# A change to a kernel

A Trainium2 kernel in raw Bass. Each change is traced through the code before it is run; then its result is given, and at the end why.

## The inputs

The reference program's inputs, by name, type and shape:

~~~text
x: float32 [32, 256, 256]
ctx_1024: float32 [32, 77, 256]
mask_1xSxS2_ff0: float32 [1, 256, 77]
g_xattn: float32 [2]
g_ffn: float32 [2]
L0_xattn_kernel_q: float32 [1, 1, 256, 256]
L0_xattn_kernel_k: float32 [1, 1, 256, 256]
L0_xattn_kernel_v: float32 [1, 1, 256, 256]
L0_xattn_bias_q: float32 [256]
L0_xattn_bias_k: float32 [256]
L0_xattn_bias_v: float32 [256]
L0_ffn_k0: bool [512, 1024]
L0_ffn_k1: bool [1024, 1024]
L0_ffn_k2: bool [1024, 256]
L0_ffn_s0: float32 []
L0_ffn_s1: float32 []
L0_ffn_s2: float32 []
L1_xattn_Wq: float32 [256, 256]
L1_xattn_Wkv: float32 [32, 256]
L1_xattn_Wc: float32 [256, 256]
L1_ffn_gate_w: float32 [256, 64]
L1_ffn_shared_gate_w: float32 [256, 1]
L1_ffn_shared_gate_up_w: float32 [256, 1024]
L1_ffn_shared_down_w: float32 [512, 256]
L1_ffn_expert_gate_up_w: float32 [64, 256, 256]
L1_ffn_expert_down_w: float32 [64, 128, 256]
~~~

## The kernel

This version passes the check below. Parts that the changes do not touch are left out, as marked.

~~~python
from contextlib import ExitStack
import numpy as np
import concourse.bass as bass
from concourse import mybir
F32 = mybir.dt.float32
F16 = mybir.dt.float16
BF16 = mybir.dt.bfloat16
I32 = mybir.dt.int32
U32 = mybir.dt.uint32
U8 = mybir.dt.uint8
ALU = mybir.AluOpType
ACT = mybir.ActivationFunctionType
AX = mybir.AxisListType.X
P = 128
NB, S, D = 32, 256, 256
S2 = 77
T2, C2 = S // P, D // P
F = 1024
FK = F // P
H, DH = 16, 16
# ... lines 21 to 23 left out
E, IE, IS, CAP, TOPK = 64, 128, 512, 128, 8
SK = IS // P
NT = NB * S
XR = D + E
EPS = 1e-5
WS = 64.0
HS = 1.0 / 32
NEG = -1e30
GUESS = float(0x5F3759DF - (2 ** 23 + 2 ** 31) // 2)
def w(eng, sem, value):
    if isinstance(value, int) and value <= 0:
        return
    eng.wait_ge(sem, value)
class Many:
    def __init__(self, sem, per):
        self.sem, self.per = sem, per
    def nth(self, j, b):
        return b * self.per + j + 1
class Steps:
    def __init__(self, eng, sem, per):
        self.eng, self.sem, self.per = eng, sem, per
    def start(self, b):
        self.base, self.k = b * self.per, 0
    def did(self, ins):
        ins.then_inc(self.sem, 1)
        self.k += 1
        assert self.k <= self.per
    def wait(self):
        self.eng.wait_ge(self.sem, self.base + self.k)
    def end(self):
        assert self.k == self.per, (self.k, self.per)
def build(nc, x, ctxT, maskT, g_xattn, g_ffn, wq0, wk0, wv0, bq0, bk0, bv0, k0, k1, k2, s0, s1, s2,
          wqT1, wkvT1, wcT1, gates_w, sgu_w, sdown_w, egu_w, edown_w, out, xrows, table):
    es = ExitStack()
    with es:
        def sb(name, shape, dt=F32):
            return es.enter_context(nc.sbuf_tensor(name, shape, dt))
        def sem(name):
            return es.enter_context(nc.semaphore(name))
        def sems(name, n):
            return [sem(f"{name}{i}") for i in range(n)]
        def many(name, per):
            return Many(sem(name), per)
        bank = [es.enter_context(nc.psum_tensor(f"bank{i}", [P, 512], F32)) for i in range(2)]
        ps_lg = es.enter_context(nc.psum_tensor("ps_lg", [P, 2, 512], F32))
        ps_pt0 = es.enter_context(nc.psum_tensor("ps_pt0", [P, 512], F32))
        ps_m = es.enter_context(nc.psum_tensor("ps_m", [P, 512], F32))
        ps_tr = es.enter_context(nc.psum_tensor("ps_tr", [P, 512], F32))
        ps_yo = es.enter_context(nc.psum_tensor("ps_yo", [P, 512], F32))
        ps_pt = [ps_pt0, ps_yo]
        def two(ap):
            return ap[:, :].rearrange("p (a n) -> p a n", a=2)
# ... lines 76 to 87 left out
        G0X, F0, G1X, G1F = (sc[:, i:i + 1] for i in range(4))
# ... lines 89 to 106 left out
        dn_h, dn_l = sb("dn_h", [P, SK, D], F16), sb("dn_l", [P, SK, D], F16)
# ... lines 108 to 113 left out
        x0 = sb("x0", [P, T2, D])
        ctx = sb("ctx", [P, C2, S2])
        ctx_h, ctx_l = sb("ctx_h", [P, C2, P], F16), sb("ctx_l", [P, C2, P], F16)
# ... lines 117 to 129 stand in the diff
        v32r = sb("v32r", [S2, D])
        vp32 = sb("vp32", [S2, DH])
        kr32 = sb("kr32", [P, S2])
        s32 = sb("s32", [S2, S])
# ... lines 134 to 139 stand in the diff
        cx_h, cx_l = sb("cx_h", [P, C2, S2], F16), sb("cx_l", [P, C2, S2], F16)
        kr_h, kr_l = sb("kr_h", [P, S2], F16), sb("kr_l", [P, S2], F16)
# ... lines 142 to 159 left out
        x3 = sb("x3", [P, T2, D])
# ... lines 161 to 163 left out
        ac = sb("ac", [P, SK, S])
        ac_h, ac_l = sb("ac_h", [P, SK, S], F16), sb("ac_l", [P, SK, S], F16)
# ... lines 166 to 198 left out
        consts2 = sem("consts2")
# ... lines 200 to 205 left out
        table_dma = sem("table_dma")
        x_in, ctx_in = sem("x_in"), sem("ctx_in")
# ... lines 208 to 213 stand in the diff
        l0_rdy, l0_hi, l0_lo = (many(n, FK // 2) for n in ("l0_rdy", "l0_hi", "l0_lo"))
        l1_rdy, l1_hi, l1_lo = (many(n, FK // 2) for n in ("l1_rdy", "l1_hi", "l1_lo"))
        l2_rdy, x2_ok = sem("l2_rdy"), sem("x2_ok")
# ... lines 217 to 221 left out
        cnt_rdy, mrow_ok, vc_ok = sem("cnt_rdy"), sem("mrow_ok"), sem("vc_ok")
        lg_rdy, z_ok, p_ok = (many(n, 4) for n in ("lg_rdy", "z_ok", "p_ok"))
        pt_rdy, pt_hi_ok, pt_lo_ok = (many(n, 8) for n in ("pt_rdy", "pt_hi_ok", "pt_lo_ok"))
        av_rdy, av_ev = many("av_rdy", 4), many("av_ev", 4)
        av_dve, mx_dve = sem("av_dve"), sem("mx_dve")
        wc_rdy, x3_ok = sem("wc_rdy"), sem("x3_ok")
# ... lines 228 to 234 stand in the diff
        e_gu, e_th, e_ac, e_ach, e_acl = (sems(n, 2) for n in ("e_gu", "e_th", "e_ac", "e_ach", "e_acl"))
        e_dn, e_y, e_dve, e_wh = (sems(n, 2) for n in ("e_dn", "e_y", "e_dve", "e_wh"))
# ... lines 237 to 257 left out
        def _(sp):
# ... lines 259 to 262 left out
            sp.dma_start(bqk[:, 0, :], bq0).then_inc(small_dma, 16)
            sp.dma_start(bqk[:, 1, :], bk0).then_inc(small_dma, 16)
            sp.dma_start(mT[:, :], maskT).then_inc(small_dma, 16)
            sp.wait_ge(consts, 1)
            sp.dma_start(table.rearrange("(p n) o -> p (n o)", p=P), sent[:, :]).then_inc(table_dma, 16)
            for i, (src, _, _) in enumerate(splits):
                w(sp, setup_lo, i)
                sp.dma_start(staged(src), src).then_inc(setup_dma, 16)
            for i, (src, c, n) in enumerate(bools):
# ... lines 272 to 280 stand in the diff
                sp.wait_ge(ch_ok, b + 1)
                sp.wait_ge(ln_nm[3], b + 1)
                sp.dma_start(xrows[bass.ds(b * S, S)].rearrange("(t p) n -> p t n", p=P), xr[:, :, :]).then_inc(xr_out, 16)
# ... lines 284 to 299 stand in the diff
            store_x4(NB - 1)
            store_rows(NB - 1)
            sp.wait_ge(scattered, 16 * T2 * TOPK * NB)
            def load_expert(par, i):
                e = 2 * i + par
                w(sp, e_out[par], 16 * i)
                sp.dma_start(eid[par][:, :], table[bass.ds(e * CAP, CAP)]).then_inc(e_id[par], 16)
                w(sp, e_split[par], i)
                sp.dma_start(ew[par][:, 0:2, :], egu_w[bass.ds(e, 1)].rearrange("o (c p) n -> p (o c) n", p=P)).then_inc(e_w[par], 16)
# ... lines 309 to 317 left out
        def _(pool):
# ... lines 319 to 338 left out
            g.iota(ebase[:, :], pattern=[[-CAP, E]], base=NT, channel_multiplier=0,
                   allow_small_or_imprecise_dtypes=True).then_inc(consts2, 1)
            g.iota(tokf[:, :], pattern=[[P, T2]], base=-S, channel_multiplier=1,
                   allow_small_or_imprecise_dtypes=True).then_inc(consts2, 1)
            g.memset(ones16[:, :], 1.0).then_inc(consts2, 1)
            g.memset(epsc[:, :], EPS).then_inc(consts2, 1)
            g.memset(carry[:, :], 0.0).then_inc(consts2, 1)
            g.memset(ctx_h[:, :, :], 0.0).then_inc(consts2, 1)
            g.memset(ctx_l[:, :, :], 0.0).then_inc(consts2, 1)
            for par in range(2):
# ... lines 349 to 355 stand in the diff
                return g.tensor_tensor(pool_pad[:, site:site + 1], epsc[:, :], epsc[:, :], ALU.mult)
            def split_ctx(b):
# ... lines 358 to 360 left out
                plain(0)
                g.tensor_copy(ctx_h[:, :, 0:S2], ctx[:, :, :]).then_inc(ctx_hi, 1)
                pool.wait_ge(ctx_hi, b + 1)
                g.tensor_tensor(ctx_l[:, :, 0:S2], ctx[:, :, :], ctx_h[:, :, 0:S2], ALU.subtract).then_inc(ctx_split, 1)
# ... lines 365 to 370 left out
            def take_keys(b):
# ... lines 372 to 379 left out
                g.tensor_tensor(kr_l[:, :], kr32[:, :], kr_h[:, :], ALU.subtract).then_inc(handoff, 1)
# ... lines 381 to 384 left out
            def scatter(b):
# ... lines 386 to 398 stand in the diff
                    split_ctx(n + 1)
# ... lines 400 to 412 stand in the diff
            pool.wait_ge(xr_out, 16 * NB)
            pool.wait_ge(x4_out, 16 * NB)
            def gather(par, i):
                pool.wait_ge(e_id[par], 16 * i + 16)
                w(pool, e_y[par], i)
                if not isinstance(i, int):
                    plain(3 + par).then_inc(pad_ok, 1)
# ... lines 420 to 448 left out
        def _(act):
# ... lines 450 to 452 left out
            for i, (src, hi, lo) in enumerate(splits):
                act.wait_ge(setup_dma, 16 * (i + 1))
                if hi is None:
                    for h in range(HC):
                        last = a.activation(wkr_h[:, :, h * DH:(h + 1) * DH], staged(src), ACT.Copy, scale=WS)
                    last.then_inc(setup_hi, 1)
                else:
# ... lines 460 to 466 stand in the diff
            def tr_high(i, b, dst):
                act.wait_ge(tr_rdy[i], b + 1)
                a.activation(dst[:, :, :], two(ps_tr), ACT.Copy).then_inc(tr_hi[i], 1)
            def a_kv(b):
                act.wait_ge(kv_rdy, b + 1)
                w(act, s_rdy, b)
                w(act, handoff, b)
                for c in range(C2):
                    a.activation(kp32[:, c, :], ps_lg[:, 0, c * P:(c + 1) * P], ACT.Relu, bias=bqk[:, 1, c:c + 1], scale=1 / WS)
                a.activation(kr32[:, :], ps_lg[:, 0, 2 * P:2 * P + S2], ACT.Copy, scale=1 / WS).then_inc(kp_ev, 1)
            def a_vals(b):
                act.wait_ge(v_ev, b + 1)
                a.activation(vp32[:, :], ps_pt0[0:S2, D:VN], ACT.Copy, scale=1 / WS).then_inc(vp_ev, 1)
                w(act, sv_rdy, b)
                a.activation(v32r[:, :], v32[:, :], ACT.Relu).then_inc(vr_ev, 1)
            def a_q(b):
                act.wait_ge(q_rdy, b + 1)
                for c in range(C2):
                    ins = a.activation(q32[:, c, :], ps_lg[:, 1, c * S:(c + 1) * S], ACT.Relu, bias=bqk[:, 0, c:c + 1], scale=1 / WS)
                ins.then_inc(q_ev, 1)
            def a_s(b):
                act.wait_ge(s_rdy, b + 1)
                w(act, l_ok, b)
                a.activation(s32[:, :], ps_lg[0:S2, 0, 0:S], ACT.Relu, scale=1 / 16.0).then_inc(s_ev, 1)
            def a_sv(b):
                act.wait_ge(sv_rdy, b + 1)
                w(act, x1_ok, b)
                a.activation(o32[:, :, :], ps_lg[:, 1, :].rearrange("p (t n) -> p t n", t=T2), ACT.Relu).then_inc(sv_ev, 1)
            def b_l0(j, b):
                act.wait_ge(l0_rdy.sem, l0_rdy.nth(j, b))
                a.activation(h0_h[:, 2 * j:2 * j + 2, :], two(bank[j % 2]), ACT.Relu).then_inc(l0_hi.sem, 1)
            def b_l1(j, b):
                act.wait_ge(l1_rdy.sem, l1_rdy.nth(j, b))
                w(act, l2_rdy, b)
                a.activation(h1_h[:, 2 * j:2 * j + 2, :], two(bank[j % 2]), ACT.Relu).then_inc(l1_hi.sem, 1)
            def c_qp(b):
                act.wait_ge(qp_rdy, b + 1)
                a.activation(qp_h[:, :, :], two(ps_m), ACT.Copy, scale=1 / WS).then_inc(qp_hi, 1)
# ... lines 505 to 522 left out
            def d_gu(j, b):
# ... lines 524 to 547 stand in the diff
                        c_pt(2 * r + 1, c)
                        if r < 3:
# ... lines 550 to 607 stand in the diff
                w(act, e_dn[par], i)
                a.activation(ew_h[par][:, :, :], ew[par][:, :, :], ACT.Copy, scale=WS).then_inc(e_wh[par], 1)
                act.wait_ge(e_tr[par], i + 1)
                a.activation(eg_h[par][:, :, :], ps_tr[:, 0:D].rearrange("p (c n) -> p c n", c=C2), ACT.Copy).then_inc(e_trh[par], 1)
# ... lines 612 to 614 left out
                a.activation(ea_h[par][:, :], eac[par][:, :], ACT.Copy).then_inc(e_ach[par], 1)
# ... lines 616 to 621 left out
        def _(pe):
            mm = nc.tensor.matmul
            def three(out_, parts, start=True, stop=True):
                seq = [(sh, mh) for sh, sl, mh, ml in parts] + [(sh, ml) for sh, sl, mh, ml in parts] \
                    + [(sl, mh) for sh, sl, mh, ml in parts]
                for i, (s_, m_) in enumerate(seq):
                    ins = mm(out_, s_, m_, start=(start and i == 0), stop=(stop and i == len(seq) - 1))
                return ins
            def transposes(i, b, src):
                pe.wait_ge(ln_nm[i], b + 1)
                for t in range(T2):
                    for c in range(C2):
                        ins = nc.tensor.transpose(two(ps_tr)[:, c, t * P:(t + 1) * P], src[:, t, c * P:(c + 1) * P], ident[:, :])
                ins.then_inc(tr_rdy[i], 1)
            def a_kv(b):
# ... lines 637 to 642 left out
            def a_vals(b):
                three(ps_pt0[:, 0:VN],
                      [(ctx_h[:, c, :], ctx_l[:, c, :], wv_h[:, c, :], wv_l[:, c, :]) for c in range(C2)]).then_inc(v_rdy, 1)
# ... lines 646 to 650 left out
            def a_q(b):
                pe.wait_ge(tr_lo[0], b + 1)
                feature_major(ps_lg[:, 1, :].rearrange("p (a n) -> p a n", a=2), wq_h, wq_l, xt_h[0], xt_l[0]).then_inc(q_rdy, 1)
            def a_s(b):
                pe.wait_ge(kp_ev, b + 1)
                pe.wait_ge(q_ev, b + 1)
                for c in range(C2):
                    ins = mm(ps_lg[:, 0, 0:S], kp32[:, c, :], q32[:, c, :], start=(c == 0), stop=(c == C2 - 1))
                ins.then_inc(s_rdy, 1)
            def a_sv(b):
                pe.wait_ge(l_ok, b + 1)
                pe.wait_ge(vr_ev, b + 1)
                for t in range(T2):
                    ins = mm(ps_lg[:, 1, t * D:(t + 1) * D], l32[:, t * P:(t + 1) * P], v32r[:, :], start=True, stop=True)
                ins.then_inc(sv_rdy, 1)
# ... lines 666 to 701 left out
            def c_qp(b):
                pe.wait_ge(tr_lo[2], b + 1)
                feature_major(two(ps_m), wp_h, wp_l, xt_h[2], xt_l[2]).then_inc(qp_rdy, 1)
# ... lines 705 to 755 left out
            def c_att(b):
                pe.wait_ge(av_ev.sem, av_ev.nth(3, b))
                for t in range(T2):
                    for c in range(C2):
                        ins = nc.tensor.transpose(two(ps_tr)[:, c, t * P:(t + 1) * P], att[:, t, c * P:(c + 1) * P], ident[:, :])
                ins.then_inc(tr_rdy[4], 1)
            def token_major(dst, xh, xl, wh, wl, kk):
                for t in range(T2):
                    tt = slice(t * P, (t + 1) * P)
                    ins = three(dst[:, t, :], [(xh[:, c, tt], xl[:, c, tt], wh[:, c, :], wl[:, c, :]) for c in range(kk)])
                return ins
# ... lines 767 to 774 left out
            def d_gu(j, b):
# ... lines 776 to 784 left out
            def d_cp(b):
# ... lines 786 to 791 left out
                for t in range(T2):
# ... lines 793 to 892 stand in the diff
            first(None, None, 0, None)
            second(None, None, 0)
            first(0, None, 1, None)
            second(0, None, 1)
# ... lines 897 to 910 stand in the diff
            pe.wait_ge(gu_ac.sem, gu_ac.nth(3, NB - 1))
            def expert(par, i):
# ... lines 913 to 927 left out
                three(ps_lg[:, par, 0:D], [(ea_h[par][:, :], ea_l[par][:, :], ew_h[par][:, 2, :], ew_l[par][:, 2, :])]).then_inc(e_dn[par], 1)
            expert(0, 0)
            expert(1, 0)
            with pe.Fori(1, E // 2) as i:
                expert(0, i)
                expert(1, i)
# ... lines 934 to 940 stand in the diff
            rch = Steps(dve, rt_dve, 11)
            dve.wait_ge(small_dma, 16 * 9)
            dve.wait_ge(gates_tanh, 1)
            setup = Steps(dve, setup_dve, 14)
            setup.start(0)
            def do(ins):
                setup.did(ins)
# ... lines 948 to 964 left out
            for i, (src, hi, lo) in enumerate(splits):
                dve.wait_ge(setup_hi, i + 1)
                if hi is None:
                    for h in range(HC):
                        hs = slice(h * DH, (h + 1) * DH)
                        last = v.scalar_tensor_tensor(wkr_l[:, :, hs], staged(src), WS, wkr_h[:, :, hs], ALU.mult, ALU.subtract)
# ... lines 971 to 988 left out
            def ln_stats(g, k, *srcs):
                ch = ln_chain[g]
                ch.start(k)
                for place, src, made, used in srcs:
                    w(dve, *used)
                    dve.wait_ge(*made)
                    for t in range(T2):
                        last = v.bn_stats(stats[g][:, place * T2 + t, :], src[:, t, :])
                ch.did(last)
                ch.wait()
                plain(8 + g)
                for place, *_ in srcs:
# ... lines 1001 to 1038 stand in the diff
            def a_v(b):
                dve.wait_ge(v_rdy, b + 1)
                w(dve, vr_ev, b)
                v.scalar_tensor_tensor(v32[:, :], ps_pt0[0:S2, 0:D], 1 / WS, bv[0:S2, :], ALU.mult, ALU.add).then_inc(v_ev, 1)
            def a_l(b):
                dve.wait_ge(s_ev, b + 1)
                w(dve, sv_rdy, b)
# ... lines 1046 to 1052 stand in the diff
                dve.wait_ge(hi.sem, hi.nth(j, b))
                v.scalar_tensor_tensor(hl[:, 2 * j:2 * j + 2, :], two(bank[j % 2]), 0.0, hh[:, 2 * j:2 * j + 2, :],
                                       ALU.max, ALU.subtract).then_inc(lo.sem, 1)
            def b_l0(j, b):
                b_lo(l0_hi, l0_lo, h0_h, h0_l, j, b)
            def b_l1(j, b):
# ... lines 1059 to 1067 stand in the diff
            def c_argmax(b):
                dve.wait_ge(am_rdy, b + 1)
                cch.start(b)
                plain(1)
                for t in range(T2):
                    last = v.max(am8[:, t, :], ps_tr[:, t * S2:(t + 1) * S2])
                cch.did(last)
                cch.wait()
                plain(2)
                for t in range(T2):
                    last = v.max_index(ami[:, t, :], am8[:, t, :], ps_tr[:, t * S2:(t + 1) * S2])
# ... lines 1079 to 1082 left out
                for t in range(T2):
                    last = v.tensor_scalar(hot[:, t, :], iota_k[:, :], amf[:, t:t + 1], None, ALU.is_equal)
# ... lines 1085 to 1136 left out
            def d_choose(b):
# ... lines 1138 to 1140 left out
                for t in range(T2):
                    last = v.max(e8[:, t, :], ex[:, t, :])
# ... lines 1143 to 1145 left out
                for t in range(T2):
                    last = v.match_replace(erp[:, t, :], e8[:, t, :], ex[:, t, :], -1.0)
# ... lines 1148 to 1154 left out
                for t in range(T2):
                    last = v.scalar_tensor_tensor(xr[:, t, D:XR], ex[:, t, :], er8[:, t:t + 1], chosen[:, t, :], ALU.mult, ALU.mult)
                last.then_inc(ch_ok, 1)
            def d_slots(b):
# ... lines 1159 to 1169 left out
                plain(6)
                for t in range(T2):
                    last = v.max(v8[:, t, :], val[:, t, :])
                rch.did(last)
                rch.did(v.tensor_scalar(tokf[:, :], tokf[:, :], float(S), None, ALU.add))
                rch.wait()
                v.tensor_copy(toki[:, :], tokf[:, :]).then_inc(tok_ok, 1)
                v.tensor_scalar(slot[:, :, :], v8[:, :, :], -1.0, float(NT), ALU.mult, ALU.add).then_inc(slots_ok, 1)
# ... lines 1178 to 1192 stand in the diff
                v.tensor_scalar(sgc[:, :], sgt[:, :], 1.0, G1F, ALU.add, ALU.mult).then_inc(sg_ok, 1)
                dve.wait_ge(sg_ok, b + 1)
                for t in range(T2):
                    last = v.scalar_tensor_tensor(x4[:, t, :], two(ps_yo)[:, t, :], sgc[:, t:t + 1], x3[:, t, :], ALU.mult, ALU.add)
# ... lines 1197 to 1222 stand in the diff
                        c_pt(2 * r + 1, c)
                        if r < 3:
                            c_max(r + 1, c)
                    if n is not None and r == 1:
                        b_l1(2, n)
                    if c is not None:
# ... lines 1229 to 1284 stand in the diff
                v.scalar_tensor_tensor(ew_l[par][:, :, :], ew[par][:, :, :], WS, ew_h[par][:, :, :], ALU.mult, ALU.subtract).then_inc(e_split[par], 1)
                dve.wait_ge(e_trh[par], i + 1)
                v.tensor_tensor(eg_l[par][:, :, :], ps_tr[:, 0:D].rearrange("p (c n) -> p c n", c=C2), eg_h[par][:, :, :],
                                ALU.subtract).then_inc(e_trl[par], 1)
                v.tensor_scalar(ewt[par][:, :], xg[par][:, bass.ds(D + 2 * i + par, 1)], sc[:, 7:8], None, ALU.mult)
                dve.wait_ge(e_th[par], i + 1)
                v.scalar_tensor_tensor(ega[par][:, :], eth[par][:, :], 1.0, bank[par][:, 0:P], ALU.add, ALU.mult).then_inc(e_dve[par], 1)
# ... lines 1292 to 1303 left out
def kernel(**inputs):
# ... lines 1305 to 1323 left out
    for name, v in f.items():
        v = np.ascontiguousarray(v)
        arrays[f"in_{name}"] = v
        args.append(nc.dram_tensor(f"in_{name}", v.shape, mybir.dt.from_np(v.dtype), kind="ExternalInput").ap())
# ... lines 1328 to 1333 left out
~~~

## The check

Each version is built for the chip and then run in the instruction-level simulator with its race detector on. The run must end, and the outputs must be finite and agree with the reference within bounds. A version can fail by a data race, a semaphore race, a deadlock, NaN or inf, wrong values, a read of memory that it has not written, or a refusal by the build. The simulator fills memory that was never written with NaN and refuses most reads of bytes that still belong to an earlier tile.

## Change 1, to the kernel above

~~~diff
--- before.py
+++ after.py
@@ -117,13 +117,13 @@
         xn = [sb(f"xn{i}", [P, T2, D]) for i in range(3)]
         xt_h = [sb(f"xt{i}_h", [P, C2, S], F16) for i in range(4)]
         xt_l = [sb(f"xt{i}_l", [P, C2, S], F16) for i in range(4)]
-        LN_SIZE = (1, 2, 1)
+        LN_SIZE = (2, 1, 1)
         stats = [sb(f"stats{g}", [P, T2 * k, 6]) for g, k in enumerate(LN_SIZE)]
         mv = [sb(f"mv{g}", [P, T2 * k, 2]) for g, k in enumerate(LN_SIZE)]
-        nt = [sb(f"nt{g}", [P, 3, T2 * k]) for g, k in enumerate(LN_SIZE)]
+        nt = [sb(f"nt{g}", [P, 2, T2 * k]) for g, k in enumerate(LN_SIZE)]
         rs_g = [sb(f"rs{g}", [P, T2 * k]) for g, k in enumerate(LN_SIZE)]
         nb_g = [sb(f"nb{g}", [P, T2 * k]) for g, k in enumerate(LN_SIZE)]
-        rs, nb = ([v[0][:, :], v[1][:, 0:T2], v[1][:, T2:2 * T2], v[2][:, :]] for v in (rs_g, nb_g))
+        rs, nb = ([v[0][:, 0:T2], v[1][:, :], v[0][:, T2:2 * T2], v[2][:, :]] for v in (rs_g, nb_g))
         q32 = sb("q32", [P, C2, S])
         kp32 = sb("kp32", [P, C2, P])
         v32 = sb("v32", [S2, D])
@@ -134,6 +134,7 @@
         l32 = sb("l32", [S2, S])
         o32 = sb("o32", [P, T2, D])
         x1 = sb("x1", [P, T2, D])
+        x1_kept = sb("x1_kept", [P, T2, D])
         h0_h, h0_l = sb("h0_h", [P, FK, S], F16), sb("h0_l", [P, FK, S], F16)
         h1_h, h1_l = sb("h1_h", [P, FK, S], F16), sb("h1_l", [P, FK, S], F16)
         x2 = sb("x2", [P, T2, D])
@@ -208,6 +209,7 @@
         ln_cf, ln_nm, ln_dve = sems("ln_cf", 3), sems("ln_nm", 4), sems("ln_dve", 3)
         tr_rdy, tr_hi, tr_lo = (sems(n, 5) for n in ("tr_rdy", "tr_hi", "tr_lo"))
         ctx_split, kv_rdy, v_rdy = sem("ctx_split"), sem("kv_rdy"), sem("v_rdy")
+        x1_copied = sem("x1_copied")
         kp_ev, v_ev, vr_ev, vp_ev = sem("kp_ev"), sem("v_ev"), sem("vr_ev"), sem("vp_ev")
         q_rdy, q_ev, s_rdy, s_ev, l_ok = sem("q_rdy"), sem("q_ev"), sem("s_rdy"), sem("s_ev"), sem("l_ok")
         sv_rdy, sv_ev, x1_ok = sem("sv_rdy"), sem("sv_ev"), sem("x1_ok")
@@ -228,7 +230,7 @@
         rt_rdy, rt_max, rt_exp, rt_dve, ch_ok = (sem(n) for n in ("rt_rdy", "rt_max", "rt_exp", "rt_dve", "ch_ok"))
         cp_rdy, pos_ev, slots_ok, scattered, xr_out = (sem(n) for n in ("cp_rdy", "pos_ev", "slots_ok", "scattered", "xr_out"))
         gu_rdy, gu_th, gu_ac, gu_dve = many("gu_rdy", 4), many("gu_th", 4), many("gu_ac", 4), sem("gu_dve")
-        ac_hi, ac_lo = sem("ac_hi"), sem("ac_lo")
+        ac_hi, ac_lo = many("ac_hi", 4), many("ac_lo", 4)
         dn_rdy, x4_ok, x4_out, tok_ok = sem("dn_rdy"), sem("x4_ok"), sem("x4_out"), sem("tok_ok")
         e_id, e_w, e_out, e_x = (sems(n, 2) for n in ("e_id", "e_w", "e_out", "e_x"))
         e_split, e_tr, e_trh, e_trl = (sems(n, 2) for n in ("e_split", "e_tr", "e_trh", "e_trl"))
@@ -272,9 +274,10 @@
                 w(sp, setup_lo, nsplit + i)
                 sp.dma_start(stage32[:, 0:c * n // 4].rearrange("p (c n) -> p c n", c=c),
                              src.rearrange("(c p) n -> p c n", p=P)).then_inc(setup_dma, 16)
-            def load(b):
+            def load_x(b):
                 w(sp, x1_ok, b)
                 sp.dma_start(x0[:, :, :], x[bass.ds(b, 1)].rearrange("o (t p) d -> p (o t) d", p=P)).then_inc(x_in, 16)
+            def load_ctx(b):
                 w(sp, ctx_split, b)
                 sp.dma_start(ctx[:, :, :], ctxT[bass.ds(b, 1)].rearrange("o (c p) k -> p (o c) k", p=P)).then_inc(ctx_in, 16)
             def store_rows(b):
@@ -284,16 +287,26 @@
             def store_x4(b):
                 sp.wait_ge(x4_ok, b + 1)
                 sp.dma_start(out[bass.ds(b * S, S)].rearrange("(t p) n -> p t n", p=P), x4[:, :, :]).then_inc(x4_out, 16)
-            for n in range(4):
-                load(n)
-            for n in (1, 2):
-                if n == 2:
-                    store_rows(0)
+            load_x(0)
+            load_ctx(0)
+            load_x(1)
+            load_ctx(1)
+            load_x(2)
+            load_ctx(2)
+            load_x(3)
+            store_x4(0)
+            load_ctx(3)
+            store_rows(0)
+            load_x(4)
+            store_x4(1)
+            with sp.Fori(3, NB - 2) as n:
+                load_ctx(n + 1)
+                store_rows(n - 2)
+                load_x(n + 2)
                 store_x4(n - 1)
-            with sp.Fori(3, NB - 1) as n:
-                load(n + 1)
-                store_rows(n - 2)
-                store_x4(n - 1)
+            load_ctx(NB - 1)
+            store_rows(NB - 4)
+            store_x4(NB - 3)
             store_rows(NB - 3)
             store_x4(NB - 2)
             store_rows(NB - 2)
@@ -349,7 +362,7 @@
                 g.memset(xg[par][:, :], 0.0).then_inc(consts2, 1)
             g.memset(vc_h[:, :], 0.0).then_inc(consts2, 1)
             g.memset(vc_l[:, :], 0.0).then_inc(consts2, 1)
-            g.memset(mv[1][:, :, :], 0.0).then_inc(consts2, 1)
+            g.memset(mv[0][:, :, :], 0.0).then_inc(consts2, 1)
             g.memset(pool_pad[:, :], 0.0).then_inc(consts2, 1)
             pool.wait_ge(consts2, 23)
             def plain(site):
@@ -386,13 +399,19 @@
                 pool.wait_ge(slots_ok, b + 1)
                 pool.wait_ge(tok_ok, b + 1)
                 if not isinstance(b, int):
-                    plain(2)
+                    plain(0)
                 for t in range(T2):
                     for k in range(TOPK):
                         g.indirect_dma_start(
                             out=table, out_offset=bass.IndirectOffsetOnAxis(ap=slot[:, t, k:k + 1], axis=0),
                             in_=toki[:, t:t + 1], in_offset=None, bounds_check=NT - 1, oob_is_err=False,
                         ).then_inc(scattered, 16)
+            def keep_x1(b):
+                pool.wait_ge(x1_ok, b + 1)
+                w(pool, x2_ok, b)
+                if not isinstance(b, int):
+                    plain(2)
+                g.tensor_copy(x1_kept[:, :, :], x1[:, :, :]).then_inc(x1_copied, 1)
             def rows(n, split=True):
                 take_ctx(n)
                 if split:
@@ -400,13 +419,18 @@
                 take_keys(n)
             pool.wait_ge(table_dma, 16)
             split_ctx(0)
+            keep_x1(0)
             rows(0)
+            keep_x1(1)
             rows(1)
+            keep_x1(2)
             rows(2)
             scatter(0)
+            keep_x1(3)
             with pool.Fori(3, NB - 1) as n:
                 rows(n)
                 scatter(n - 2)
+                keep_x1(n + 1)
             rows(NB - 1, split=False)
             for b in range(NB - 3, NB):
                 scatter(b)
@@ -460,7 +484,7 @@
                     a.activation(hi, staged(src), ACT.Copy, scale=WS).then_inc(setup_hi, 1)
             act.wait_ge(consts2, 23)
             def ln_norm(i, b, src, dst):
-                act.wait_ge(ln_cf[(0, 1, 1, 2)[i]], b + (2 if i == 2 else 1))
+                act.wait_ge(ln_cf[(0, 1, 0, 2)[i]], b + (3 if i == 2 else 1))
                 for t in range(T2):
                     ins = a.activation(dst[:, t, 0:D], src[:, t, :], ACT.Identity, bias=nb[i][:, t:t + 1], scale=rs[i][:, t:t + 1])
                 ins.then_inc(ln_nm[i], 1)
@@ -524,24 +548,30 @@
                 act.wait_ge(gu_rdy.sem, gu_rdy.nth(j, b))
                 w(act, gu_ac.sem, gu_ac.nth(j, b - 1))
                 a.activation(th[:, j, :], bank[j % 2][:, 0:S], ACT.Tanh, scale=0.5 / WS).then_inc(gu_th.sem, 1)
-            def d_ac(b):
-                act.wait_ge(gu_ac.sem, gu_ac.nth(3, b))
+            def d_ac(j, b):
+                act.wait_ge(gu_ac.sem, gu_ac.nth(j, b))
                 w(act, dn_rdy, b)
-                a.activation(ac_h[:, :, :], ac[:, :, :], ACT.Copy).then_inc(ac_hi, 1)
+                a.activation(ac_h[:, j, :], ac[:, j, :], ACT.Copy).then_inc(ac_hi.sem, 1)
             def first(n, c, m, d):
                 if n is not None:
                     w(act, l1_rdy.sem, l1_rdy.nth(3, n - 1))
-                    for j in range(4):
-                        b_l0(j, n)
+                    b_l0(0, n)
+                    b_l0(1, n)
+                if c is not None:
+                    tr_high(2, c, xt_h[2])
+                if n is not None:
+                    b_l0(2, n)
+                    b_l0(3, n)
+                if c is not None:
+                    c_qp(c)
+                if m is not None:
+                    tr_high(0, m, xt_h[0])
+                if n is not None:
                     b_l1(0, n)
-                if m is not None:
-                    ln_norm(0, m, x0, xn[0])
                 if c is not None:
                     c_exp(0, c)
                 if n is not None:
                     b_l1(1, n)
-                if m is not None:
-                    tr_high(0, m, xt_h[0])
                 for r in range(4):
                     if c is not None:
                         c_pt(2 * r, c)
@@ -550,58 +580,59 @@
                             c_exp(r + 1, c)
                     if n is not None and r == 1:
                         b_l1(2, n)
+                if n is not None:
+                    b_l1(3, n)
+            def second(n, c, m, l):
+                if m is not None:
+                    a_q(m)
                 if c is not None:
                     tr_high(4, c, at_h)
-                if n is not None:
-                    b_l1(3, n)
-            def second(n, c, m):
-                if m is not None:
-                    a_q(m)
+                if m is not None:
                     a_kv(m)
+                    a_vals(m)
+                    a_s(m)
+                    a_sv(m)
                 if c is not None:
                     w(act, xr_out, 16 * c)
                     ln_norm(3, c, x3, xr)
-                if m is not None:
-                    a_vals(m)
-                    a_s(m)
-                if c is not None:
                     tr_high(3, c, xt_h[3])
                 if m is not None:
-                    a_sv(m)
+                    ln_norm(1, m, x1, xn[1])
                 if c is not None:
                     d_route(c)
                     d_gu(0, c)
                     d_gu(1, c)
+                    d_ac(0, c)
+                if m is not None:
+                    tr_high(1, m, xt_h[1])
+                if c is not None:
+                    d_ac(1, c)
                     d_gu(2, c)
-                if m is not None:
-                    ln_norm(1, m, x1, xn[1])
+                    d_gu(3, c)
+                    d_ac(2, c)
+                    d_ac(3, c)
                 if n is not None:
                     ln_norm(2, n, x2, xn[2])
-                if m is not None:
-                    tr_high(1, m, xt_h[1])
-                if c is not None:
-                    d_gu(3, c)
-                if n is not None:
-                    tr_high(2, n, xt_h[2])
-                if c is not None:
-                    d_ac(c)
-                if n is not None:
-                    c_qp(n)
+                if l is not None:
+                    ln_norm(0, l, x0, xn[0])
+            ln_norm(0, 0, x0, xn[0])
             first(None, None, 0, None)
-            second(None, None, 0)
+            second(None, None, 0, 1)
             first(0, None, 1, None)
-            second(0, None, 1)
+            second(0, None, 1, 2)
             first(1, 0, 2, None)
-            second(1, 0, 2)
+            second(1, 0, 2, 3)
             first(2, 1, 3, 0)
-            second(2, 1, 3)
-            with act.Fori(3, NB - 1) as n:
+            second(2, 1, 3, 4)
+            with act.Fori(3, NB - 2) as n:
                 first(n, n - 1, n + 1, n - 2)
-                second(n, n - 1, n + 1)
+                second(n, n - 1, n + 1, n + 2)
+            first(NB - 2, NB - 3, NB - 1, NB - 4)
+            second(NB - 2, NB - 3, NB - 1, None)
             first(NB - 1, NB - 2, None, NB - 3)
-            second(NB - 1, NB - 2, None)
+            second(NB - 1, NB - 2, None, None)
             first(None, NB - 1, None, NB - 2)
-            second(None, NB - 1, None)
+            second(None, NB - 1, None, None)
             first(None, None, None, NB - 1)
             def expert(par, i):
                 act.wait_ge(e_w[par], 32 * i + 32)
@@ -793,100 +824,103 @@
                     ins = mm(ps_tr[:, T2 * E:(T2 + 1) * E], ones16[:, :], chosen[:, t, :], start=(t == 0), stop=(t == T2 - 1))
                 ins.then_inc(cp_rdy, 1)
             def d_dn(b):
-                pe.wait_ge(ac_lo, b + 1)
                 w(pe, x2_ok, b + 2 if not isinstance(b, int) else min(b + 2, NB))
-                token_major(two(ps_yo), ac_h, ac_l, dn_h, dn_l, SK).then_inc(dn_rdy, 1)
+                for t in range(T2):
+                    tt = slice(t * P, (t + 1) * P)
+                    for k in range(SK):
+                        pe.wait_ge(ac_lo.sem, ac_lo.nth(k, b))
+                        ins = three(two(ps_yo)[:, t, :], [(ac_h[:, k, tt], ac_l[:, k, tt], dn_h[:, k, :], dn_l[:, k, :])],
+                                    start=(k == 0), stop=(k == SK - 1))
+                ins.then_inc(dn_rdy, 1)
             def first(n, c, m, d):
                 if n is not None:
-                    for j in range(4):
-                        b_l0(j, n)
-                if c is not None:
+                    b_l0(0, n)
+                    b_l0(1, n)
+                if c is not None:
+                    if n is None:
+                        pe.wait_ge(tr_lo[3], c)
+                    transposes(2, c, xn[2])
+                if n is not None:
+                    b_l0(2, n)
+                    b_l0(3, n)
+                if c is not None:
+                    c_qp(c)
+                if m is not None:
+                    if c is None and n is not None:
+                        pe.wait_ge(tr_lo[1], n + 1)
+                    transposes(0, m, xn[0])
+                if n is not None:
+                    b_l1(0, n)
+                if c is not None:
+                    if m is not None:
+                        pe.wait_ge(tr_lo[0], m + 1)
                     c_am(c)
                 if n is not None:
-                    b_l1(0, n)
                     b_l1(1, n)
+                    b_l1(2, n)
                 if c is not None:
                     c_cnt(c)
+                if n is not None:
+                    b_l1(3, n)
+                if c is not None:
+                    if n is not None:
+                        pe.wait_ge(x1_ok, n + 1)
+                    c_lg(0, c)
                 if d is not None:
                     if c is not None:
                         pe.wait_ge(vc_ok, c + 1)
                     d_cp(d)
-                if n is not None:
-                    b_l1(2, n)
-                if c is not None:
-                    if n is not None:
-                        pe.wait_ge(x1_ok, n + 1)
-                    c_lg(0, c)
-                if n is not None:
-                    b_l1(3, n)
-                if m is not None:
-                    if d is not None:
-                        pe.wait_ge(pos_ev, d + 1)
-                    elif c is not None:
-                        pe.wait_ge(vc_ok, c + 1)
-                    elif n is not None:
-                        pe.wait_ge(tr_lo[1], n + 1)
-                    transposes(0, m, xn[0])
                 for r in range(4):
                     if c is not None:
                         c_pt(2 * r, c)
                         c_pt(2 * r + 1, c)
                         if r < 3:
                             c_lg(r + 1, c)
-                    if n is not None and (r < 3 or c is None):
+                    if n is not None:
                         b_l1(4 + r, n)
                     if c is not None:
                         c_av(r, c)
-                if c is not None:
-                    if n is not None:
-                        b_l1(7, n)
-                    if m is not None:
-                        pe.wait_ge(tr_lo[0], m + 1)
-                    elif d is not None:
-                        pe.wait_ge(pos_ev, d + 1)
-                    c_att(c)
-            def second(n, c, m):
+            def second(n, c, m, d=None):
                 if m is not None:
                     if c is not None:
                         pe.wait_ge(z_ok.sem, z_ok.nth(3, c))
                         pe.wait_ge(pt_lo_ok.sem, pt_lo_ok.nth(6, c))
                     a_q(m)
                 if c is not None:
+                    if d is not None:
+                        pe.wait_ge(pos_ev, d + 1)
+                    c_att(c)
+                if m is not None:
+                    a_kv(m)
+                    a_vals(m)
+                if c is not None:
                     c_wc(c)
                 if m is not None:
-                    a_kv(m)
+                    a_s(m)
                 if n is not None:
                     b_l2(0, n)
                 if m is not None:
-                    a_vals(m)
-                    a_s(m)
+                    a_sv(m)
                 if c is not None:
                     pe.wait_ge(tr_lo[4], c + 1)
                     transposes(3, c, xr)
                 if n is not None:
                     b_l2(1, n)
-                if m is not None:
-                    a_sv(m)
                 if c is not None:
                     if m is not None:
                         pe.wait_ge(vp_ev, m + 1)
                     d_route(c)
-                    for j in range(SK):
-                        d_gu(j, c)
+                    d_gu(0, c)
+                    d_gu(1, c)
                 if m is not None:
                     if c is not None:
                         pe.wait_ge(tr_lo[3], c + 1)
                     else:
                         pe.wait_ge(tr_lo[0], m + 1)
                     transposes(1, m, xn[1])
-                if n is not None:
-                    if m is not None:
-                        pe.wait_ge(tr_lo[1], m + 1)
-                    else:
-                        pe.wait_ge(tr_lo[3], c + 1)
-                    transposes(2, n, xn[2])
-                    c_qp(n)
-                if c is not None:
+                if c is not None:
+                    d_gu(2, c)
+                    d_gu(3, c)
                     d_dn(c)
             pe.wait_ge(consts2, 23)
             pe.wait_ge(setup_lo, nsplit + 3)
@@ -897,14 +931,16 @@
             first(1, 0, 2, None)
             second(1, 0, 2)
             first(2, 1, 3, 0)
-            second(2, 1, 3)
-            with pe.Fori(3, NB - 1) as n:
+            second(2, 1, 3, 0)
+            with pe.Fori(3, NB - 2) as n:
                 first(n, n - 1, n + 1, n - 2)
-                second(n, n - 1, n + 1)
+                second(n, n - 1, n + 1, n - 2)
+            first(NB - 2, NB - 3, NB - 1, NB - 4)
+            second(NB - 2, NB - 3, NB - 1, NB - 4)
             first(NB - 1, NB - 2, None, NB - 3)
-            second(NB - 1, NB - 2, None)
+            second(NB - 1, NB - 2, None, NB - 3)
             first(None, NB - 1, None, NB - 2)
-            second(None, NB - 1, None)
+            second(None, NB - 1, None, NB - 2)
             first(None, None, None, NB - 1)
             pe.wait_ge(x4_ok, NB)
             pe.wait_ge(tr_lo[3], NB)
@@ -934,7 +970,7 @@
         @block.vector
         def _(dve):
             v = nc.vector
-            ln_chain = [Steps(dve, ln_dve[g], 13) for g in range(3)]
+            ln_chain = [Steps(dve, ln_dve[g], 10) for g in range(3)]
             def plain(site):
                 v.memset(dve_pad[:, site:site + 1], 0.0)
             cch = Steps(dve, c_dve, 5)
@@ -1001,38 +1037,33 @@
                     for t in range(T2):
                         last = v.bn_aggr(mv[g][:, place * T2 + t, :], stats[g][:, place * T2 + t, :])
                 ch.did(last)
-            def ln_coef(g):
+            def ln_coef(g, between=()):
                 ch = ln_chain[g]
-                y = rs_g[g][:, :]
-                half, square, step = (nt[g][:, k, :] for k in range(3))
+                y = rs_g[g]
+                half, step = nt[g][:, 0, :], nt[g][:, 1, :]
                 ch.wait()
                 ch.did(v.tensor_scalar(half, mv[g][:, :, 1], EPS, -0.5, ALU.add, ALU.mult))
                 ch.wait()
-                ch.did(v.tensor_scalar(y.bitcast(I32), half.bitcast(I32), -0.5, GUESS, ALU.mult, ALU.add))
+                ch.did(v.tensor_scalar(y[:, :].bitcast(I32), half.bitcast(I32), -0.5, GUESS, ALU.mult, ALU.add))
                 for _ in range(3):
                     ch.wait()
-                    ch.did(v.tensor_tensor(square, y, y, ALU.mult))
+                    for k in range(T2 * LN_SIZE[g]):
+                        last = v.scalar_tensor_tensor(step[:, k:k + 1], y[:, k:k + 1], y[:, k:k + 1], half[:, k:k + 1],
+                                                      ALU.mult, ALU.mult)
+                    ch.did(last)
                     ch.wait()
-                    ch.did(v.tensor_tensor(step, square, half, ALU.mult))
-                    ch.wait()
-                    ch.did(v.scalar_tensor_tensor(y, step, 1.5, y, ALU.add, ALU.mult))
+                    ch.did(v.scalar_tensor_tensor(y[:, :], step, 1.5, y[:, :], ALU.add, ALU.mult))
                 ch.wait()
-                v.scalar_tensor_tensor(nb_g[g][:, :], mv[g][:, :, 0], -1.0, y, ALU.mult, ALU.mult).then_inc(ln_cf[g], 1)
+                v.scalar_tensor_tensor(nb_g[g][:, :], mv[g][:, :, 0], -1.0, y[:, :], ALU.mult, ALU.mult).then_inc(ln_cf[g], 1)
                 ch.end()
-            def ln_first(b):
-                ln_stats(0, b, (0, x0, (x_in, 16 * b + 16), (ln_nm[0], b)))
+            def ln_pair(n, l):
+                srcs = []
+                if n is not None:
+                    srcs.append((1, x2, (x2_ok, n + 1), (ln_nm[2], n)))
+                if l is not None:
+                    srcs.append((0, x0, (x_in, 16 * l + 16), (ln_nm[0], l)))
+                ln_stats(0, l if n is None else n + 2, *srcs)
                 ln_coef(0)
-            def ln_middle(n, m):
-                srcs = []
-                if n is not None:
-                    srcs.append((1, x2, (x2_ok, n + 1), (ln_nm[2], n)))
-                if m is not None:
-                    srcs.append((0, x1, (x1_ok, m + 1), (ln_nm[1], m)))
-                ln_stats(1, m if n is None else n + 1, *srcs)
-                ln_coef(1)
-            def ln_last(b):
-                ln_stats(2, b, (0, x3, (x3_ok, b + 1), (ln_nm[3], b)))
-                ln_coef(2)
             def tr_low(i, b, lo, hi):
                 dve.wait_ge(tr_hi[i], b + 1)
                 v.tensor_tensor(lo[:, :, :], two(ps_tr), hi[:, :, :], ALU.subtract).then_inc(tr_lo[i], 1)
@@ -1046,7 +1077,7 @@
                 v.tensor_tensor(l32[:, :], s32[:, :], mT[:, :], ALU.add).then_inc(l_ok, 1)
             def a_x1(b):
                 dve.wait_ge(sv_ev, b + 1)
-                w(dve, x2_ok, b)
+                w(dve, x1_copied, b)
                 w(dve, ln_nm[1], b)
                 v.scalar_tensor_tensor(x1[:, :, :], o32[:, :, :], G0X, x0[:, :, :], ALU.mult, ALU.add).then_inc(x1_ok, 1)
             def b_lo(hi, lo, hh, hl, j, b):
@@ -1059,9 +1090,10 @@
                 b_lo(l1_hi, l1_lo, h1_h, h1_l, j, b)
             def b_x2(b):
                 dve.wait_ge(l2_rdy, b + 1)
+                dve.wait_ge(x1_copied, b + 1)
                 w(dve, x3_ok, b)
                 w(dve, ln_nm[2], b)
-                v.scalar_tensor_tensor(x2[:, :, :], two(ps_yo), F0, x1[:, :, :], ALU.mult, ALU.add).then_inc(x2_ok, 1)
+                v.scalar_tensor_tensor(x2[:, :, :], two(ps_yo), F0, x1_kept[:, :, :], ALU.mult, ALU.add).then_inc(x2_ok, 1)
             def c_qp(b):
                 dve.wait_ge(qp_hi, b + 1)
                 v.scalar_tensor_tensor(qp_l[:, :, :], two(ps_m), 1 / WS, qp_h[:, :, :], ALU.mult, ALU.subtract).then_inc(qp_lo, 1)
@@ -1178,15 +1210,13 @@
                 rch.end()
             def d_gu(j, b):
                 dve.wait_ge(gu_th.sem, gu_th.nth(j, b))
-                if j == 0:
-                    w(dve, ac_lo, b)
                 two_ = two(bank[j % 2])
                 v.scalar_tensor_tensor(ga[:, j, :], th[:, j, :], 1.0, two_[:, 0, :], ALU.add, ALU.mult).then_inc(gu_dve, 1)
                 dve.wait_ge(gu_dve, 4 * b + j + 1)
                 v.scalar_tensor_tensor(ac[:, j, :], ga[:, j, :], 0.5 / (WS * WS), two_[:, 1, :], ALU.mult, ALU.mult).then_inc(gu_ac.sem, 1)
-            def d_ac(b):
-                dve.wait_ge(ac_hi, b + 1)
-                v.tensor_tensor(ac_l[:, :, :], ac[:, :, :], ac_h[:, :, :], ALU.subtract).then_inc(ac_lo, 1)
+            def d_ac(j, b):
+                dve.wait_ge(ac_hi.sem, ac_hi.nth(j, b))
+                v.tensor_tensor(ac_l[:, j, :], ac[:, j, :], ac_h[:, j, :], ALU.subtract).then_inc(ac_lo.sem, 1)
             def d_x4(b):
                 dve.wait_ge(dn_rdy, b + 1)
                 w(dve, x4_out, 16 * b)
@@ -1197,26 +1227,30 @@
                 last.then_inc(x4_ok, 1)
             def first(n, c, m, d):
                 if n is not None:
-                    for j in range(4):
-                        b_l0(j, n)
-                if c is not None:
-                    c_argmax(c)
+                    b_l0(0, n)
+                    b_l0(1, n)
+                if c is not None:
+                    tr_low(2, c, xt_l[2], xt_h[2])
+                if n is not None:
+                    b_l0(2, n)
+                    b_l0(3, n)
+                if c is not None:
+                    c_qp(c)
+                if m is not None:
+                    tr_low(0, m, xt_l[0], xt_h[0])
                 if d is not None:
                     d_choose(d)
+                if c is not None:
+                    c_argmax(c)
                 if n is not None:
                     b_l1(0, n)
                 if c is not None:
                     c_counts(c)
-                if m is not None:
-                    ln_first(m)
-                if c is not None:
                     c_max(0, c)
                 if n is not None:
                     b_l1(1, n)
                 if d is not None:
                     d_slots(d)
-                if m is not None:
-                    tr_low(0, m, xt_l[0], xt_h[0])
                 for r in range(4):
                     if c is not None:
                         c_pt(2 * r, c)
@@ -1229,56 +1263,63 @@
                         c_norm(r, c)
                 if n is not None:
                     b_l1(3, n)
+            def second(n, c, m, l):
                 if c is not None:
                     tr_low(4, c, at_l, at_h)
-            def second(n, c, m):
+                if m is not None:
+                    a_v(m)
                 if c is not None:
                     c_x3(c)
-                    ln_last(c)
-                if m is not None:
-                    a_v(m)
+                    ln_stats(2, c, (0, x3, (x3_ok, c + 1), (ln_nm[3], c)))
+                if m is not None:
                     a_l(m)
                 if c is not None:
+                    ln_coef(2)
+                if m is not None:
+                    a_x1(m)
+                    ln_stats(1, m, (0, x1, (x1_ok, m + 1), (ln_nm[1], m)))
+                if c is not None:
                     tr_low(3, c, xt_l[3], xt_h[3])
+                if m is not None:
+                    ln_coef(1)
+                if c is not None:
                     d_max(c)
+                    d_gu(0, c)
                 if n is not None:
                     b_x2(n)
-                if m is not None:
-                    a_x1(m)
-                if c is not None:
-                    d_gu(0, c)
+                if c is not None:
                     d_gu(1, c)
-                if n is not None or m is not None:
-                    ln_middle(n, m)
-                if c is not None:
+                    d_ac(0, c)
+                if m is not None:
+                    tr_low(1, m, xt_l[1], xt_h[1])
+                if c is not None:
+                    d_ac(1, c)
                     d_gu(2, c)
-                if m is not None:
-                    tr_low(1, m, xt_l[1], xt_h[1])
-                if c is not None:
                     d_gu(3, c)
-                if n is not None:
-                    tr_low(2, n, xt_l[2], xt_h[2])
-                if c is not None:
-                    d_ac(c)
-                if n is not None:
-                    c_qp(n)
+                    d_ac(2, c)
+                    d_ac(3, c)
+                if n is not None or l is not None:
+                    ln_pair(n, l)
                 if c is not None:
                     d_x4(c)
+            ln_pair(None, 0)
             first(None, None, 0, None)
-            second(None, None, 0)
+            second(None, None, 0, 1)
             first(0, None, 1, None)
-            second(0, None, 1)
+            second(0, None, 1, 2)
             first(1, 0, 2, None)
-            second(1, 0, 2)
+            second(1, 0, 2, 3)
             first(2, 1, 3, 0)
-            second(2, 1, 3)
-            with dve.Fori(3, NB - 1) as n:
+            second(2, 1, 3, 4)
+            with dve.Fori(3, NB - 2) as n:
                 first(n, n - 1, n + 1, n - 2)
-                second(n, n - 1, n + 1)
+                second(n, n - 1, n + 1, n + 2)
+            first(NB - 2, NB - 3, NB - 1, NB - 4)
+            second(NB - 2, NB - 3, NB - 1, None)
             first(NB - 1, NB - 2, None, NB - 3)
-            second(NB - 1, NB - 2, None)
+            second(NB - 1, NB - 2, None, None)
             first(None, NB - 1, None, NB - 2)
-            second(None, NB - 1, None)
+            second(None, NB - 1, None, None)
             first(None, None, None, NB - 1)
             def expert(par, i):
                 dve.wait_ge(e_wh[par], i + 1)
~~~

### Trace

1. Hunks in order.
- Layer-norm buffers: group 0 becomes the pair (x0 place 0, x2 place 1), group 1 x1, group 2 x3; `nt` has 2 rows.
- `x1_kept` and `x1_copied` are new; `ac_hi`/`ac_lo` become four per batch.
- SP: `load` splits into `load_x`, `load_ctx`, with loop `Fori(3, NB - 2)`.
- Pool: the zeroed buffer is now `mv[0]`; `scatter` pads site 0; `keep_x1` is added.
- ACT: `ln_norm` counts, `d_ac(j, b)`, new order, `ln_norm(0, l)` one stage early.
- PE: `d_dn` per k; T2 (`transposes(2)`), `c_qp`, `c_att`, `c_wc` and `d_cp` move (ps_tr, ps_m, ps_yo).
- DVE: chain length 10, new Newton step, `ln_pair`, x2 from `x1_kept`, new order.

2. Chain length. `ln_stats` makes 2 `did`, half and guess 2, three rounds of 2 make 6: total 10, equal to `Steps(dve, ln_dve[g], 10)`. The step is y·y·half, with half = -0.5(var+eps), then `(step + 1.5) * y`: the same Newton formula. Four (or two) column instructions fill every column of `step`; the last one increments and `ch.wait()` follows. The Trainium skill's VectorE page says a same-engine read-after-write needs such a semaphore. `y[:, k:k+1]` is a legal fp32 [P,1] scalar.

3. Counts of `ln_cf[0]`. Pairs are (None,0) k=0, (None,1) k=1, (0,2) k=2, (n,n+2) k=n+2, (NB-3,NB-1) k=NB-1, (NB-2,None) k=NB, (NB-1,None) k=NB+1. They are consecutive. `ln_norm(0,b)` waits b+1: b=2 waits 3, posted by k=2. `ln_norm(2,b)` waits b+3: b=0 waits 3; b=NB-1 waits NB+2, posted by k=NB+1.

4. Can a pair overwrite `rs0`/`nb0` under ACT? In full pairs `used` gives `ln_nm[2]>=n` and `ln_nm[0]>=n+2`. Pair (NB-2,None) waits only `ln_nm[2]>=NB-2`, while `ln_norm(0,NB-1)` comes after that norm. Between them DVE runs `tr_low(0,NB-1)`, which waits `tr_hi[0]`, which follows `tr_rdy[0]`, which follows PE's `wait_ge(ln_nm[0], NB)`. Closed transitively.

5. First use of `mv[0]`. `ln_pair(None,0)` fills place 0 only, and the coefficients read place 1. The memset of `mv[0]` writes it. DVE's wait on `consts2` would be in lines 948 to 964 or 971 to 988, which are left out. The use is earlier than `mv[1]`'s was, since it now precedes `first(None,None,0,None)`. The printed lines do not settle this; ACT and PE both print a wait of 23 before their main part.

6. SP order, does a store block a needed load? n=1: `load_ctx(2)`, `load_x(3)` (x1_ok>=3, from second(1,0,2,3)), then `store_x4(0)`. DVE's `ln_pair(1,3)` precedes `d_x4(0)` and needs x_in 64, issued before the store. n=2: ctx 3, rows 0, x 4, x4 1. Loop n=3: ctx 4, rows 1, x 5, x4 2. Last n=NB-3 loads x NB-1; the tail loads ctx NB-1, then rows NB-4 and x4 NB-3. Every index occurs once. `load_x(l)` waits for x1(l-1), after which x0's old readers are finished.

7. `x1_kept`. Pool writes it after `x1_ok>=b+1` and `x2_ok>=b`; `b_x2(b)` waits `x1_copied>=b+1`; `a_x1(b)` waits `x1_copied>=b` and `ln_nm[1]>=b`. Every overwrite and read is ordered. Pool calls are 0,1,2,3, then n+1 for n=3..NB-2, ending at NB-1: NB copies. Does `keep_x1(n+1)` block `rows`? It follows `rows(n)`, whose `split_ctx(n+1)` feeds `a_kv(n+1)`, which leads to x1(n+1). At the start `split_ctx(0)` precedes `keep_x1(0)`, and `a_kv(0)` waits handoff 0, so nothing from `rows(0)` is needed. x2(n) needs copy n, made one stage before. No cycle. The bodies of `take_ctx` and `take_keys` are partly left out.

8. ps_tr in a middle trip, PE: T2(c), T0(m), am, cnt, cp(d), T4, T3, T1. T2 follows `b_l0(0,n)`, whose operand is xt[1](n), with its wait left out; for n None the line `pe.wait_ge(tr_lo[3], c)` covers T3(NB-2), count NB-1=c. T0 follows `c_qp`, which waits `tr_lo[2]`. c_am waits `tr_lo[0]>=m+1`. d_cp waits `vc_ok`. c_att waits `pos_ev>=d+1`. T3 waits `tr_lo[4]`, T1 waits `tr_lo[3]`. For second(1,0,2), d is None: ps_tr was last read by DVE in argmax/counts, ahead of `c_max(0,0)`, and `av_ev` descends from that maximum.

9. Cycle test in `first`. DVE: argmax, b_l1(0), counts, max(0), b_l1(1), slots. PE: b_l1(0), am, b_l1(1), b_l1(2), cnt, b_l1(3), lg(0), cp. PE's eight calls form pairs, so DVE's b_l1(1) needs PE calls 2 and 3, both before cp. ACT's exp(0) sits before its b_l1(1) and needs lg(0), which does not need bank 1 evacuated again. At r=1 DVE's b_l1(2) needs PE calls 4 and 5; call 5 precedes c_av(1). No cycle.

10. Cycle test in `second`. PE: q, att, kv, vals, wc, s, l2(0), sv, T3. ACT: q, tr4, kv, vals, s, sv, norm3. DVE: tr4, v, x3, stats2, l, coef2, x1. `a_l` needs s_ev; PE `a_s` follows wc, which x3 needs. norm3 needs coef2, and coef2 needs x3 and stats2 and stands behind `a_l` in DVE's order. x1 needs sv_ev, before norm3. `xr_out>=16c` comes from `store_rows(c-1)`, before `load_x`. Then tr3, norm1, route, gu, T1 match on all three engines; gu(2) needs gu_ac(0), already produced.

11. c_wc after a_vals: could it take ps_pt0? Its body is left out, but the old order wrote ps_pt0 in `a_vals` after c_wc with no `x3_ok` wait printed there, so sharing would have clobbered it. ps_m for `c_qp(c)`: it waits `tr_lo[2]`, after all DVE and ACT reads of the previous stage.

12. `d_dn`. Waits `ac_lo.nth(k,b)` = 4b+k+1. Each t runs k=0..3 with start only at k=0, and t=0 is complete before t=1, so the bank-wide clearing the Trainium skill's PSUM page describes harms no open group. Its last wait still covers all gu banks for the next b_l0. The removed `w(dve, ac_lo, b)` guarded `ac` against DVE's own read in `d_ac` of batch b-1; PE's `ac_lo` waits in `d_dn(b-1)` and DVE's `dn_rdy` wait in `d_x4(b-1)` cover that read, and DVE's own `ac_hi` wait in `d_ac(j,b-1)` orders ACT's read before the rewrite. `ac_l`'s rewrite follows ACT's `dn_rdy` wait through `ac_hi`. ps_yo: `x2_ok>=c+2` precedes dn.

13. x2, xn and xt. xn[2] is rewritten after `tr_high(2,n-1)` on ACT, xn[0] after `tr_high(0,m)`. `b_x2(n)` follows x3(n-1) and waits `ln_nm[2]>=n`. xt[2] and qp are rewritten after ACT's exp(3) of the previous batch. Space grows 2 KiB a partition for `x1_kept`; the total cannot be formed.

14. Weighing. No printed path fails. The riskiest new access is ACT's use of the shared `rs0`/`nb0` against the next pair, closed by `ln_nm[0]`, `ln_nm[2]` and, at the end, `tr_low(0)`. What remains is DVE's unseen `consts2` wait for `mv[0]` and the unseen pool waits. The forecast is a pass.

Verdict before the run: it passes the check (chance of passing: 80 in 100).

### Result

The version passed the check.

## Why change 1 passed

A near version deadlocked:

~~~text
DeadlockException: Deadlock detected!
simulate(): machine quiescent with 32 timeline(s) still parked — deadlock:
  core 0 I-1077: parked on SemWait { wait: SyncWait { sync_type: semaphore, id: 111, ant_name: Some("ln_cf0"), wait_mode: sem_ge_imm, wait_value: Some(5), wait_reg: None }, receive_overhead_ns: 8 }
  core 0 I-108: parked on SemWait { wait: SyncWait { sync_type: semaphore, id: 206, ant_name: Some("x4_ok"), wait_mode: sem_ge_imm, wait_value: Some(2), wait_reg: None }, receive_overhead_ns: 0 }
[cut]
~~~

From that version to this one:

~~~diff
--- before.py
+++ after.py
@@ -275,7 +275,8 @@
                 sp.dma_start(stage32[:, 0:c * n // 4].rearrange("p (c n) -> p c n", c=c),
                              src.rearrange("(c p) n -> p c n", p=P)).then_inc(setup_dma, 16)
-            def load(b):
+            def load_x(b):
                 w(sp, x1_ok, b)
                 sp.dma_start(x0[:, :, :], x[bass.ds(b, 1)].rearrange("o (t p) d -> p (o t) d", p=P)).then_inc(x_in, 16)
+            def load_ctx(b):
                 w(sp, ctx_split, b)
                 sp.dma_start(ctx[:, :, :], ctxT[bass.ds(b, 1)].rearrange("o (c p) k -> p (o c) k", p=P)).then_inc(ctx_in, 16)
@@ -287,14 +288,24 @@
                 sp.wait_ge(x4_ok, b + 1)
                 sp.dma_start(out[bass.ds(b * S, S)].rearrange("(t p) n -> p t n", p=P), x4[:, :, :]).then_inc(x4_out, 16)
-            for n in range(4):
-                load(n)
-            for n in (1, 2):
-                if n == 2:
-                    store_rows(0)
+            load_x(0)
+            load_ctx(0)
+            load_x(1)
+            load_ctx(1)
+            load_x(2)
+            load_ctx(2)
+            load_x(3)
+            store_x4(0)
+            load_ctx(3)
+            store_rows(0)
+            load_x(4)
+            store_x4(1)
+            with sp.Fori(3, NB - 2) as n:
+                load_ctx(n + 1)
+                store_rows(n - 2)
+                load_x(n + 2)
                 store_x4(n - 1)
-            with sp.Fori(3, NB - 1) as n:
-                load(n + 1)
-                store_rows(n - 2)
-                store_x4(n - 1)
+            load_ctx(NB - 1)
+            store_rows(NB - 4)
+            store_x4(NB - 3)
             store_rows(NB - 3)
             store_x4(NB - 2)
~~~

The schedule now needs each x0 load a stage earlier. In `second(2, 1, 3, 4)` DVE runs `ln_pair(2, 4)`, which waits for `x_in` at 16·4 + 16 = 80, before `d_x4(1)`. SP must therefore issue the x load of batch 4 before it waits for `x4_ok` 2.

The near version kept `for n in range(4): load(n)`, so batch 4 was loaded only in the loop, behind `store_x4(1)`. The message fits this cycle. SP is parked on `x4_ok` 2, the wait of `store_x4(1)`. Another instruction is parked on `ln_cf0` 5, which is `ln_norm(2, 2, …)` with b + 3 = 5. DVE's own wait on `x_in` is likely among the cut lines.

Here `load_x(4)` stands before `store_x4(1)`. In the loop, `load_x(n + 2)` stands before `store_x4(n - 1)`, matching `ln_pair(n, n + 2)` before `d_x4(n - 1)`. The load's own wait, `x1_ok` at n + 2, is met by `a_x1(n + 1)`, which DVE runs before that pair. `store_rows(n - 2)` ahead of it needs only `ch_ok` from this trip's `first` and `ln_nm[3]` from the `second` of the trip before.

The deciding rule comes from the code: an in-order queue must not put a load behind a store whose producer needs that load. The message confirms it. The old kernel was safe because `ln_first(m)` took x0 only one stage later.

On a chip. No chip run of this version is shown, and a pass in the simulator leaves that open.

The trace in hindsight. The forecast was right. Step 6 decided it: it set `ln_pair(1,3)` and its `x_in` 64 against `store_x4(0)`, then listed x 4 before x4 1 in SP's order. That second pairing is exactly where the near version stopped, though the step worked the demand out only for the first. Step 5 left DVE's `consts2` wait open, and the pass settles it for the simulator's check. Step 7 rested partly on the left-out parts of `take_ctx` and `take_keys`. Step 8 relied on a wait left out in `b_l0`, and step 9 on the left-out PE body of `b_l1`. Step 11 inferred the buffer of `c_wc` from the old order because its body is left out. The result shows no fault there in the run.

To carry over. When a change makes a compute engine take a DMA-loaded input a stage earlier, check for the first trips and the loop that the in-order load queue issues it before any store wait whose producer comes after that use.
